# A change to a kernel

A Trainium2 kernel in raw Bass. Each change is traced through the code before it is run; then its result is given, and at the end why.

## The inputs

From the reference program:

~~~python
kernel_name = 'mk_adj_preln_d4_adj_r2_e1b605'
~~~

The reference program's inputs, by name, type and shape:

~~~text
x: float32 [128, 128, 128]
adj: float32 [128, 128]
L0_gnn_Wg0: float32 [128, 128]
L0_gnn_bg0: float32 [128]
L0_gnn_Wg1: float32 [128, 128]
L0_gnn_bg1: float32 [128]
L0_gnn_Wih: float32 [4, 512, 128]
L0_gnn_Whh: float32 [4, 512, 128]
L0_gnn_bih: float32 [4, 512]
L0_gnn_bhh: float32 [4, 512]
L1_gnn_Wqkv: float32 [128, 384]
L1_gnn_Wo: float32 [128, 128]
L2_gnn_W: float32 [3, 128, 128]
L2_gnn_bias: float32 [128]
L3_gnn_W_lin: float32 [128, 128]
L3_gnn_W_val: float32 [128, 128]
L3_gnn_a: float32 [4, 32]
L3_gnn_W_out: float32 [128, 128]
L3_gnn_src: int32 [256]
L3_gnn_dst: int32 [256]
~~~

## The kernel

This version passes the check below. Parts that the changes do not touch are left out, as marked.

~~~python
from contextlib import ExitStack
import concourse.bass as bass
from concourse import mybir
F32 = mybir.dt.float32
F32R = mybir.dt.float32r
I32 = mybir.dt.int32
ALU = mybir.AluOpType
ACT = mybir.ActivationFunctionType
AXX = mybir.AxisListType.X
P = 128
EPS = 1e-5
LOG_EPS = 1e-8
NEG = -1e30
CUT = -3e38
SLOPE = 0.2
I, F, G, O = range(4)
def sync_names(nc, ctx, names):
    return {n: ctx.enter_context(nc.semaphore(n)) for n in names.split()}
def four_layers(nc, x_in, adj, adjT, Wg0, bg0, Wg1, bg1, WihT, WhhT, bihT, bhhT, WqkvT, Wo, W2, bias2,
                WlvT, a_col, WoutT, src_row, src_col, dst_row, dst_col, out):
    B = x_in.shape[0]
    T = C = P
    SKIPS = WihT.shape[1] // (4 * P)
    HEADS = a_col.shape[1]
    DH = C // HEADS
    E = src_row.shape[1]
    EC = E // P
    NB = 16
    TURNS = B // NB
    with ExitStack() as ctx:
        def sb(name, shape, dt=F32):
            return ctx.enter_context(nc.sbuf_tensor(name, shape, dt))
        passed = ctx.enter_context(nc.semaphore("passed"))
        def wait_apart(eng, sem, value):
            eng.wait_ge(sem, value)
            eng.sem_inc(passed, 1)
        def scope():
            stack = ctx.enter_context(ExitStack())
            return stack, lambda name, shape, dt=F32: stack.enter_context(nc.sbuf_tensor(name, shape, dt))
        x = sb("x", [P, B, C])
        ps = ctx.enter_context(nc.psum_tensor("ps", [P, 8, 512], F32))
        ident = sb("ident", [P, P])
# ... lines 43 to 54 left out
        w_lv = sb("w_lv", [P, 2, P])
        w_out = sb("w_out", [P, P])
        a_blk = sb("a_blk", [P, HEADS])
        iota_p = sb("iota_p", [P, EC])
        hot_s = sb("hot_s", [P, E])
        hot_d = sb("hot_d", [P, E])
        hot_sd = sb("hot_sd", [P, E])
        hot_sT = sb("hot_sT", [P, EC, P])
        hot_dT = sb("hot_dT", [P, EC, P])
        same = sb("same", [P, EC, E])
        cut_f = sb("cut_f", [P, E])
        cut_b = sb("cut_b", [P, E])
        log_a = sb("log_a", [P, EC])
        half = sb("half", [P, NB])
        stats = sb("stats", [P, NB, 6])
        mv = sb("mv", [P, NB, 2])
        rstd = sb("rstd", [P, NB])
        hn = sb("hn", [P, NB, C])
# ... lines 73 to 75 left out
        part, tmp = scope()
# ... lines 77 to 98 left out
        S = sync_names(nc, ctx, "ld_x0 ld_x ld_w made pool_link dve_link act_link pe_link")
        with nc.Block() as block:
            @block.sync
            def _(sp):
                sp.dma_start(x[:, 0:NB, :], x_in[0:NB].rearrange("b t c -> t b c")).then_inc(S["ld_x0"], 16)
                for dst, s in ((w_g[:, 0], Wg0), (w_g[:, 1], Wg1), (w_raw[:, 0], WihT),
                               (w_raw[:, 1], WhhT), (b_ih[:], bihT), (b_hh[:], bhhT),
# ... lines 106 to 120 left out
            def _(pool):
                n = [0]
                def link(ins):
                    n[0] += 1
                    ins.then_inc(S["pool_link"], 1)
                    pool.wait_ge(S["pool_link"], n[0])
# ... lines 127 to 146 left out
                link(nc.gpsimd.affine_select(out=a_blk[:], in_=a_blk[:], compare_op=ALU.is_ge, fill=0.0,
                                             base=DH - 1, pattern=[[DH, HEADS]], channel_multiplier=-1))
                nc.gpsimd.memset(log_a[:], 0.0).then_inc(S["made"], 1)
            @block.vector
            def _(dve):
                n = [0]
                def link(ins):
                    n[0] += 1
                    ins.then_inc(S["dve_link"], 1)
                    dve.wait_ge(S["dve_link"], n[0])
# ... lines 157 to 185 left out
                link(nc.vector.tensor_tensor(hot_sd[:], hot_s[:], hot_d[:], ALU.add))
# ... lines 187 to 199 left out
                link(nc.vector.tensor_reduce(rank[:], picked[:], AXX, ALU.add))
                nc.vector.tensor_scalar(rank[:], rank[:], LOG_EPS, None, ALU.add).then_inc(S["made"], 1)
            @block.scalar
            def _(act):
                act.wait_ge(S["made"], 4)
                nc.scalar.activation(log_a[:], rank[:], ACT.Ln).then_inc(S["act_link"], 1)
            @block.tensor
            def _(pe):
# ... lines 208 to 225 left out
        part.close()
        def norm_stats(b0, k, n, done, slot=0):
            for j in range(k, k + n):
                nc.vector.bn_stats(stats[:, slot + j],
                                   x[:, bass.ds(b0 + j, 1), :].rearrange("p a c -> p (a c)")).then_inc(done, 1)
        def norm_aggr(k, n, done):
            for j in range(k, k + n):
                nc.vector.bn_aggr(mv[:, j], stats[:, j]).then_inc(done, 1)
        def norm_apply(b0, k, n, done, slot=0):
            for j in range(k, k + n):
                nc.vector.tensor_scalar(hn[:, slot + j], x[:, bass.ds(b0 + j, 1), :].rearrange("p a c -> p (a c)"),
                                        mv[:, slot + j, 0:1], rstd[:, slot + j:slot + j + 1], ALU.subtract,
                                        ALU.mult).then_inc(done, 1)
        GB = NB // 2
        CH = GB * T // 512
        CB = 512 // T
        hT = tmp0("hT", [P, 2, GB, T])
        u = tmp0("u", [P, 2, GB, C])
        H = tmp0("H", [P, 2, GB, T])
# ... lines 245 to 257 left out
        NS = len(steps)
# ... lines 259 to 261 left out
        TG, TP = gates_before[NS], parts_before[NS]
        TRANSPOSE, U0, A0, U1, A1, STEP = range(6)
        OUT = STEP + NS
        ITEMS = OUT + 1
        BEHIND = 1
        def interleave(engine, item):
            def turn(i, first, last):
                for n in range(ITEMS):
                    item(i, 0, n, not last, not first)
                    if n >= BEHIND:
                        item(i, 1, n - BEHIND, not last, not first)
                    elif not first:
                        item(i - 1, 1, n - BEHIND + ITEMS, True, True)
# ... lines 275 to 280 left out
        def at(buf, p, j, b0, nb, w):
            return buf[:, b0:b0 + nb, j:j + p * (w - 1) + 1:p]
        inner = [not st[2] for st in steps[:-1]]
        def lo_sem(g, k):
            return sa(g, "a_lo" if inner[k] else "a_lo_end")
        def lo_count(i, k):
            kinds = [z == inner[k] for z in inner]
            return i * sum(kinds) + sum(kinds[:k + 1])
        def flat(buf, nb, w):
            return buf[:, 0:nb * w].rearrange("p (b w) -> p b w", b=nb)
# ... lines 291 to 296 left out
        A = [sync_names(nc, ctx, " ".join(f"{n}{g}" for n in
# ... lines 298 to 300 left out
        def sa(g, name):
            return A[g][f"{name}{g}"]
# ... lines 303 to 504 left out
        part, tmp = scope()
        W1 = 4
        QB = NB // W1
# ... lines 508 to 515 left out
        S = sync_names(nc, ctx, "b_stats b_aggr b_var b_rstd b_aff b_hn b_hTp b_hT b_qp b_q b_sp b_s b_max b_e b_pTp "
                                "b_pT b_yp b_y b_op b_inv b_o")
        def bank(g, k):
            return ps[:, 2 * g + k]
        def by4(ap, n=QB):
            return ap.rearrange("p (b t) -> p b t", b=n)
        with nc.Block() as block:
            @block.gpsimd
            def _(pool):
                with pool.Fori(0, TURNS) as i:
                    wait_apart(pool, S["b_aggr"], i * NB + NB)
                    nc.gpsimd.tensor_scalar(rstd[:], mv[:, :, 1], EPS, None, ALU.add).then_inc(S["b_var"], 1)
                    pool.wait_ge(S["b_var"], i + 1)
                    nc.gpsimd.tensor_tensor(rstd[:], rstd[:], half[:], ALU.pow).then_inc(S["b_rstd"], 1)
                    for g in range(W1):
                        wait_apart(pool, S["b_aff"], i * NB + (g + 1) * QB)
                        nc.gpsimd.tensor_scalar(hn[:, g * QB:(g + 1) * QB], hn[:, g * QB:(g + 1) * QB], 0.0, None,
                                                ALU.max).then_inc(S["b_hn"], 1)
            @block.vector
            def _(dve):
                def norm(i, g):
                    norm_stats(i * NB, g * QB, QB, S["b_stats"])
                    wait_apart(dve, S["b_stats"], i * NB + (g + 1) * QB)
                    norm_aggr(g * QB, QB, S["b_aggr"])
# ... lines 540 to 634 left out
        part, tmp = scope()
# ... lines 636 to 638 left out
        S = sync_names(nc, ctx, "c_stats c_aggr c_var c_rstd c_aff c_hn c_xb c_zp c_z0 c_z12 c_op c_o")
        with nc.Block() as block:
            @block.gpsimd
            def _(pool):
                def turn(i, first):
                    wait_apart(pool, S["c_aggr"], i * NB + NB)
                    nc.gpsimd.tensor_scalar(rstd[:], mv[:, :, 1], EPS, None, ALU.add).then_inc(S["c_var"], 1)
                    pool.wait_ge(S["c_var"], i + 1)
                    nc.gpsimd.tensor_tensor(rstd[:], rstd[:], half[:], ALU.pow).then_inc(S["c_rstd"], 1)
                    for g in range(W1):
                        wait_apart(pool, S["c_aff"], i * NB + (g + 1) * QB)
                        nc.gpsimd.tensor_scalar(hn[:, g * QB:(g + 1) * QB], hn[:, g * QB:(g + 1) * QB], 0.0, None,
                                                ALU.max).then_inc(S["c_hn"], 1)
                    for g in range(W1):
                        if not first:
                            pool.wait_ge(S["c_o"], i * W1 - W1 + g + 1)
                        nc.gpsimd.tensor_tensor(xb[:, g * QB:(g + 1) * QB], x[:, bass.ds(i * NB + g * QB, QB), :],
                                                bias2_bc[:].unsqueeze(1).to_broadcast([P, QB, C]),
                                                ALU.add).then_inc(S["c_xb"], 1)
                turn(0, True)
                with pool.Fori(1, TURNS) as i:
                    turn(i, False)
# ... lines 661 to 690 left out
            @block.scalar
            def _(act):
                with act.Fori(0, TURNS) as i:
                    for g in range(W1):
                        act.wait_ge(S["c_zp"], i * W1 + g + 1)
                        nc.scalar.activation(z12[:, g].rearrange("p b k t -> p (b k t)").rearrange(
                            "p (a n) -> p a n", a=2), ps[:, 4 * (g % 2) + 1:4 * (g % 2) + 3],
                                             ACT.Copy).then_inc(S["c_z12"], 1)
            @block.tensor
            def _(pe):
                def turn(i, first):
                    for h in range(2):
                        for g in (2 * h, 2 * h + 1):
# ... lines 704 to 731 left out
        part, tmp = scope()
        SB = P // HEADS
        SUPER = B // SB
        NG = SB // QB
        xq = tmp("xq", [P, 2, QB, C])
        xv = tmp("xv", [P, SB, C])
        rl = tmp("rl", [P, 2, 2, 512])
        lr = tmp("lr", [P, 2, QB, E])
        hT3 = tmp("hT3", [P, 2, QB, T])
        lg = tmp("lg", [P, EC, P])
        lgT = tmp("lgT", [P, E])
        fwd = tmp("fwd", [P, E])
        bwd = tmp("bwd", [P, E])
        expT = tmp("expT", [P, E])
        ex = tmp("ex", [P, EC, P])
        att = tmp("att", [P, EC, P])
        va = tmp("va", [P, 2, EC, QB, C])
        y3 = tmp("y3", [P, 2, QB, T])
        S = sync_names(nc, ctx, "d_stats d_aggr d_var d_rstd d_aff d_hn d_hTp d_hT d_xp d_xq d_xv d_zp d_rl d_lr d_lgp d_lg "
                                "d_lgTp d_lgT d_fb d_m d_sub d_exp d_exTp d_ex d_denp d_att d_vp d_va d_yp d_y "
                                "d_op d_o d_st")
        LGB = 7
        with nc.Block() as block:
            @block.gpsimd
            def _(pool):
                with pool.Fori(0, B // NB) as i:
                    wait_apart(pool, S["d_aggr"], i * NB + NB)
                    nc.gpsimd.tensor_scalar(rstd[:], mv[:, :, 1], EPS, None, ALU.add).then_inc(S["d_var"], 1)
                    pool.wait_ge(S["d_var"], i + 1)
                    nc.gpsimd.tensor_tensor(rstd[:], rstd[:], half[:], ALU.pow).then_inc(S["d_rstd"], 1)
            @block.sync
            def _(sp):
                with sp.Fori(0, B // QB) as i:
                    sp.wait_ge(S["d_o"], i + 1)
                    sp.dma_start(out[bass.ds(i * QB, QB)].rearrange("b t c -> t b c"),
                                 x[:, bass.ds(i * QB, QB), :]).then_inc(S["d_st"], 16)
                sp.wait_ge(S["d_st"], 16 * (B // QB))
            @block.vector
            def _(dve):
                with dve.Fori(0, SUPER) as s:
                    for n in range(0, NG, 2):
                        if n % 4 == 0:
                            i = s * (SB // NB) + n // 4
                            norm_stats(i * NB, 0, NB, S["d_stats"])
                            wait_apart(dve, S["d_stats"], i * NB + NB)
                            norm_aggr(0, NB, S["d_aggr"])
                            dve.wait_ge(S["d_rstd"], i + 1)
                            norm_apply(i * NB, 0, NB, S["d_hn"])
                        for g in range(2):
                            dve.wait_ge(S["d_xp"], s * NG + n + g + 1)
                            nc.vector.tensor_copy(xv[:, (n + g) * QB:(n + g + 1) * QB],
                                                  by4(ps[:, 3 * g + 2])).then_inc(S["d_xv"], 1)
                        for g in range(2):
                            for k in range(2):
                                dve.wait_ge(S["d_rl"], (s * NG + n + g) * 2 + k + 1)
                                nc.vector.scalar_tensor_tensor(
                                    lr[:, g, 2 * k:2 * k + 2].rearrange("p b e -> p (b e)"), ps[:, 3 * g + k], SLOPE,
                                    rl[:, g, k], ALU.mult, ALU.add).then_inc(S["d_lr"], 1)
                    dve.wait_ge(S["d_lgp"], s * NG + NG)
                    for c in range(EC):
                        nc.vector.tensor_scalar(lg[:, c], ps[:, LGB, c * P:(c + 1) * P], log_a[:, c:c + 1], None,
                                                ALU.add).then_inc(S["d_lg"], 1)
                    dve.wait_ge(S["d_lgTp"], s + 1)
                    nc.vector.tensor_copy(lgT[:], ps[:, 0, 0:E]).then_inc(S["d_lgT"], 1)
                    dve.wait_ge(S["d_lgT"], s + 1)
                    nc.vector.tensor_tensor_scan(fwd[:], cut_f[:], lgT[:], 0.0, ALU.add, ALU.max).then_inc(S["d_fb"], 1)
                    nc.vector.tensor_tensor_scan(bwd[:, ::-1], cut_b[:, ::-1], lgT[:, ::-1], 0.0, ALU.add,
                                                 ALU.max).then_inc(S["d_fb"], 1)
                    dve.wait_ge(S["d_fb"], 2 * s + 2)
                    nc.vector.tensor_tensor(fwd[:], fwd[:], bwd[:], ALU.max).then_inc(S["d_m"], 1)
                    dve.wait_ge(S["d_m"], s + 1)
                    nc.vector.tensor_tensor(bwd[:], lgT[:], fwd[:], ALU.subtract).then_inc(S["d_sub"], 1)
                    dve.wait_ge(S["d_exTp"], s + 1)
                    nc.vector.tensor_copy(ex[:].rearrange("p c n -> p (c n)"), ps[:, 1, 0:E]).then_inc(S["d_ex"], 1)
                    dve.wait_ge(S["d_denp"], s + 1)
                    nc.vector.reciprocal(att[:].rearrange("p c n -> p (c n)"), ps[:, 2, 0:E]).then_inc(S["d_ex"], 1)
                    dve.wait_ge(S["d_ex"], 2 * s + 2)
                    nc.vector.tensor_tensor(att[:], att[:], ex[:], ALU.mult).then_inc(S["d_att"], 1)
                    dve.wait_ge(S["d_att"], s + 1)
                    for n in range(NG):
                        g = n % 2
                        for c in range(EC):
                            dve.wait_ge(S["d_vp"], (s * NG + n) * EC + c + 1)
                            nc.vector.tensor_tensor(
                                va[:, g, c].rearrange("p b (h d) -> p (b h) d", h=HEADS),
                                ps[:, 3 * g + c].rearrange("p (n d) -> p n d", d=DH),
                                att[:, c, n * QB * HEADS:(n + 1) * QB * HEADS].unsqueeze(2).to_broadcast(
                                    [P, QB * HEADS, DH]), ALU.mult).then_inc(S["d_va"], 1)
                        if n > 0:
                            m = n - 1
                            dve.wait_ge(S["d_op"], s * NG + m + 1)
                            xs = x[:, bass.ds(s * SB + m * QB, QB), :]
                            nc.vector.tensor_tensor(xs, xs, by4(ps[:, 3 * (m % 2) + 2]), ALU.add).then_inc(S["d_o"], 1)
                    dve.wait_ge(S["d_op"], s * NG + NG)
                    xs = x[:, bass.ds(s * SB + (NG - 1) * QB, QB), :]
                    nc.vector.tensor_tensor(xs, xs, by4(ps[:, 3 * ((NG - 1) % 2) + 2]), ALU.add).then_inc(S["d_o"], 1)
            @block.scalar
            def _(act):
                with act.Fori(0, SUPER) as s:
                    for n in range(0, NG, 2):
                        for g in range(2):
                            act.wait_ge(S["d_hTp"], s * NG + n + g + 1)
                            nc.scalar.activation(hT3[:, g], by4(ps[:, 3 * g]), ACT.Relu).then_inc(S["d_hT"], 1)
                        for g in range(2):
                            act.wait_ge(S["d_xp"], s * NG + n + g + 1)
                            nc.scalar.activation(xq[:, g], by4(ps[:, 3 * g + 1]), ACT.Copy).then_inc(S["d_xq"], 1)
                        for g in range(2):
                            for k in range(2):
                                act.wait_ge(S["d_zp"], (s * NG + n + g) * 2 + k + 1)
                                nc.scalar.activation(rl[:, g, k], ps[:, 3 * g + k], ACT.Relu,
                                                     scale=1.0 - SLOPE).then_inc(S["d_rl"], 1)
                    act.wait_ge(S["d_sub"], s + 1)
                    nc.scalar.activation(expT[:], bwd[:], ACT.Exp).then_inc(S["d_exp"], 1)
                    for n in range(NG):
                        g = n % 2
                        act.wait_ge(S["d_yp"], s * NG + n + 1)
                        nc.scalar.activation(y3[:, g], by4(ps[:, 6]), ACT.Copy).then_inc(S["d_y"], 1)
            @block.tensor
            def _(pe):
                def turn(s, first):
                    for h in range(NG // 2):
                        ns = (2 * h, 2 * h + 1)
                        for n in ns:
                            g = n % 2
                            if h > 0:
                                pe.wait_ge(S["d_lr"], (s * NG + n - 1) * 2)
                            elif not first:
                                pe.wait_ge(S["d_o"], s * NG - 2 + g + 1)
                            pe.wait_ge(S["d_hn"], (s * NG + n + 1) * QB)
                            for b in range(QB):
                                ins = nc.tensor.transpose(ps[:, 3 * g, b * T:(b + 1) * T], hn[:, (n % 4) * QB + b],
                                                          ident[:])
                            ins.then_inc(S["d_hTp"], 1)
                        for n in ns:
                            g = n % 2
                            pe.wait_ge(S["d_hT"], s * NG + n + 1)
                            for k in range(2):
                                for b in range(QB):
                                    ins = nc.tensor.matmul(ps[:, 3 * g + 1 + k, b * C:(b + 1) * C], hT3[:, g, b],
                                                           w_lv[:, k], start=True, stop=True)
                            ins.then_inc(S["d_xp"], 1)
                        for n in ns:
                            g = n % 2
                            pe.wait_ge(S["d_xq"], s * NG + n + 1)
                            pe.wait_ge(S["d_xv"], s * NG + n + 1)
                            for k in range(2):
                                for b in range(2):
                                    ins = nc.tensor.matmul(ps[:, 3 * g + k, b * E:(b + 1) * E], xq[:, g, 2 * k + b],
                                                           hot_sd[:], start=True, stop=True)
                                ins.then_inc(S["d_zp"], 1)
                        for n in ns:
                            g = n % 2
                            pe.wait_ge(S["d_lr"], (s * NG + n + 1) * 2)
                            for b in range(QB):
                                for c in range(EC):
                                    col = c * P + (n * QB + b) * HEADS
                                    ins = nc.tensor.matmul(ps[:, LGB, col:col + HEADS],
                                                           lr[:, g, b, c * P:(c + 1) * P], a_blk[:],
                                                           start=True, stop=True)
                            ins.then_inc(S["d_lgp"], 1)
                    pe.wait_ge(S["d_lg"], s * EC + EC)
                    for c in range(EC):
                        ins = nc.tensor.transpose(ps[:, 0, c * P:(c + 1) * P], lg[:, c], ident[:])
                    ins.then_inc(S["d_lgTp"], 1)
                    pe.wait_ge(S["d_exp"], s + 1)
                    for c in range(EC):
                        ins = nc.tensor.transpose(ps[:, 1, c * P:(c + 1) * P], expT[:, c * P:(c + 1) * P], ident[:])
                    ins.then_inc(S["d_exTp"], 1)
                    pe.wait_ge(S["d_ex"], 2 * s + 1)
                    for c in range(EC):
                        for k in range(EC):
                            ins = nc.tensor.matmul(ps[:, 2, c * P:(c + 1) * P], same[:, k, c * P:(c + 1) * P], ex[:, k],
                                                   start=(k == 0), stop=(k == EC - 1))
                    ins.then_inc(S["d_denp"], 1)
                    pe.wait_ge(S["d_att"], s + 1)
                    for n in range(NG + 1):
                        if n < NG:
                            g = n % 2
                            if n >= 2:
                                pe.wait_ge(S["d_va"], (s * NG + n - 1) * EC)
                            for c in range(EC):
                                nc.tensor.matmul(ps[:, 3 * g + c], hot_d[:, c * P:(c + 1) * P],
                                                 xv[:, n * QB:(n + 1) * QB].rearrange("p b c -> p (b c)"),
                                                 start=True, stop=True).then_inc(S["d_vp"], 1)
                        if n > 0:
                            m = n - 1
                            g = m % 2
                            pe.wait_ge(S["d_va"], (s * NG + m + 1) * EC)
                            if m > 0:
                                pe.wait_ge(S["d_y"], s * NG + m)
                            for b in range(QB):
                                for c in range(EC):
                                    ins = nc.tensor.matmul(ps[:, 6, b * T:(b + 1) * T], va[:, g, c, b], hot_sT[:, c],
                                                           start=(c == 0), stop=(c == EC - 1))
                            ins.then_inc(S["d_yp"], 1)
                            pe.wait_ge(S["d_y"], s * NG + m + 1)
                            if m >= 2:
                                pe.wait_ge(S["d_o"], s * NG + m - 1)
                            for b in range(QB):
                                ins = nc.tensor.matmul(ps[:, 3 * g + 2, b * C:(b + 1) * C], y3[:, g, b], w_out[:],
                                                       start=True, stop=True)
                            ins.then_inc(S["d_op"], 1)
                turn(0, True)
                with pe.Fori(1, SUPER) as s:
                    turn(s, False)
def kernel(x, adj, L0_gnn_Wg0, L0_gnn_bg0, L0_gnn_Wg1, L0_gnn_bg1, L0_gnn_Wih, L0_gnn_Whh, L0_gnn_bih, L0_gnn_bhh,
# ... lines 938 to 942 left out
    def lay(a):
        return np.ascontiguousarray(a)
# ... lines 945 to 962 left out
    for name, a in laid.items():
        a = lay(a)
        arrays[f"in_{name}"] = a
        args[name] = nc.dram_tensor(f"in_{name}", a.shape, mybir.dt.from_np(a.dtype), kind="ExternalInput").ap()
    out = nc.dram_tensor("out", x.shape, F32, kind="ExternalOutput").ap()
# ... lines 968 to 970 left out
~~~

## The check

Each version is built for the chip and then run in the instruction-level simulator with its race detector on. The run must end, and the outputs must be finite and agree with the reference within bounds. A version can fail by a data race, a semaphore race, a deadlock, NaN or inf, wrong values, a read of memory that it has not written, or a refusal by the build. The simulator fills memory that was never written with NaN and refuses most reads of bytes that still belong to an earlier tile.

## Change 1, to the kernel above

~~~diff
--- before.py
+++ after.py
@@ -57,8 +57,8 @@
         a_blk = sb("a_blk", [P, HEADS])
         iota_p = sb("iota_p", [P, EC])
         hot_s = sb("hot_s", [P, E])
-        hot_d = sb("hot_d", [P, E])
-        hot_sd = sb("hot_sd", [P, E])
+        hot_d = sb("hot_d", [P, E], F32R)
+        hot_sd = sb("hot_sd", [P, E], F32R)
         hot_sT = sb("hot_sT", [P, EC, P])
         hot_dT = sb("hot_dT", [P, EC, P])
         same = sb("same", [P, EC, E])
@@ -183,7 +183,7 @@
                 link(nc.vector.tensor_copy(w_vo[:], ps[:, 3, P:2 * P]))
                 link(nc.vector.tensor_scalar(hot_s[:], srt[:, 0], iota_p[:, 0:1], None, ALU.is_equal))
                 link(nc.vector.tensor_scalar(hot_d[:], srt[:, 1], iota_p[:, 0:1], None, ALU.is_equal))
-                link(nc.vector.tensor_tensor(hot_sd[:], hot_s[:], hot_d[:], ALU.add))
+                link(nc.vector.tensor_tensor(hot_sd[:], hot_s[:], hot_d[:].bitcast(F32), ALU.add))
                 nc.vector.memset(is_less[:], 0.0).then_inc(S["made"], 1)
                 for c in range(EC):
                     link(nc.vector.tensor_scalar(hot_sT[:, c], iota_e[:, 0:P], srt_col[:, c, 0:1], None, ALU.is_equal))
@@ -730,210 +730,273 @@
                     turn(i, False)
         part.close()
         part, tmp = scope()
-        SB = P // HEADS
-        SUPER = B // SB
-        NG = SB // QB
-        xq = tmp("xq", [P, 2, QB, C])
-        xv = tmp("xv", [P, SB, C])
-        rl = tmp("rl", [P, 2, 2, 512])
-        lr = tmp("lr", [P, 2, QB, E])
-        hT3 = tmp("hT3", [P, 2, QB, T])
-        lg = tmp("lg", [P, EC, P])
-        lgT = tmp("lgT", [P, E])
-        fwd = tmp("fwd", [P, E])
-        bwd = tmp("bwd", [P, E])
-        expT = tmp("expT", [P, E])
-        ex = tmp("ex", [P, EC, P])
-        att = tmp("att", [P, EC, P])
-        va = tmp("va", [P, 2, EC, QB, C])
-        y3 = tmp("y3", [P, 2, QB, T])
-        S = sync_names(nc, ctx, "d_stats d_aggr d_var d_rstd d_aff d_hn d_hTp d_hT d_xp d_xq d_xv d_zp d_rl d_lr d_lgp d_lg "
-                                "d_lgTp d_lgT d_fb d_m d_sub d_exp d_exTp d_ex d_denp d_att d_vp d_va d_yp d_y "
-                                "d_op d_o d_st")
-        LGB = 7
+        NG = B // QB
+        GH = QB * HEADS
+        BH = B * HEADS // P
+        xv = tmp("xv", [P, B, C])
+        hT3 = tmp("hT3", [P, QB, T])
+        xq_hi = tmp("xq_hi", [P, QB, C], F32R)
+        xq_lo = tmp("xq_lo", [P, QB, C], F32R)
+        rl = tmp("rl", [P, 2, 512])
+        lr = tmp("lr", [P, QB, E])
+        lg = tmp("lg", [P, EC, B * HEADS])
+        S = sync_names(nc, ctx, "d_stats d_aggr d_var d_rstd d_hn d_hTp d_hT d_xp d_xqh d_xql d_xv d_zp d_rl d_lr "
+                                "d_lgp d_lg")
         with nc.Block() as block:
+            def steps_of(engine, step):
+                step(0, False, True, True, True)
+                step(1, True, True, True, True)
+                with engine.Fori(2, NG - 3) as n:
+                    step(n, True, True, True, True)
+                for n in range(NG - 3, NG):
+                    step(n, True, n + 1 < NG, n + 2 < NG, n + 3 < NG)
             @block.gpsimd
             def _(pool):
-                with pool.Fori(0, B // NB) as i:
-                    wait_apart(pool, S["d_aggr"], i * NB + NB)
-                    nc.gpsimd.tensor_scalar(rstd[:], mv[:, :, 1], EPS, None, ALU.add).then_inc(S["d_var"], 1)
-                    pool.wait_ge(S["d_var"], i + 1)
-                    nc.gpsimd.tensor_tensor(rstd[:], rstd[:], half[:], ALU.pow).then_inc(S["d_rstd"], 1)
+                with pool.Fori(0, NG) as n:
+                    wait_apart(pool, S["d_aggr"], n * QB + QB)
+                    nc.gpsimd.tensor_scalar(rstd[:, 0:QB], mv[:, 0:QB, 1], EPS, None, ALU.add).then_inc(S["d_var"], 1)
+                    pool.wait_ge(S["d_var"], n + 1)
+                    nc.gpsimd.tensor_tensor(rstd[:, 0:QB], rstd[:, 0:QB], half[:, 0:QB], ALU.pow).then_inc(
+                        S["d_rstd"], 1)
+            @block.vector
+            def _(dve):
+                def norm_sums(n):
+                    norm_stats(n * QB, 0, QB, S["d_stats"])
+                    wait_apart(dve, S["d_stats"], n * QB + QB)
+                    norm_aggr(0, QB, S["d_aggr"])
+                def step(n, _before, has1, has2, has3):
+                    dve.wait_ge(S["d_xqh"], n + 1)
+                    nc.vector.tensor_tensor(xq_lo[:], by4(ps[:, 1]), xq_hi[:].bitcast(F32), ALU.subtract).then_inc(
+                        S["d_xql"], 1)
+                    if has2:
+                        dve.wait_ge(S["d_hTp"], n + 2)
+                        dve.wait_ge(S["d_rstd"], n + 3)
+                        norm_apply((n + 2) * QB, 0, QB, S["d_hn"])
+                    if has3:
+                        norm_sums(n + 3)
+                    for k in range(2):
+                        dve.wait_ge(S["d_rl"], n * 2 + k + 1)
+                        nc.vector.scalar_tensor_tensor(
+                            lr[:, 2 * k:2 * k + 2].rearrange("p b e -> p (b e)"), ps[:, 3 + k], SLOPE, rl[:, k],
+                            ALU.mult, ALU.add).then_inc(S["d_lr"], 1)
+                    if _before:
+                        add_log(n - 1)
+                def add_log(n):
+                    dve.wait_ge(S["d_lgp"], n + 1)
+                    nc.vector.tensor_tensor(lg[:, :, bass.ds(n * GH, GH)],
+                                            ps[:, 5, 0:EC * GH].rearrange("p (c m) -> p c m", c=EC),
+                                            log_a[:].unsqueeze(2).to_broadcast([P, EC, GH]), ALU.add).then_inc(
+                                                S["d_lg"], 1)
+                norm_sums(0)
+                dve.wait_ge(S["d_rstd"], 1)
+                norm_apply(0, 0, QB, S["d_hn"])
+                norm_sums(1)
+                dve.wait_ge(S["d_hTp"], 1)
+                dve.wait_ge(S["d_rstd"], 2)
+                norm_apply(QB, 0, QB, S["d_hn"])
+                norm_sums(2)
+                steps_of(dve, step)
+                add_log(NG - 1)
+            @block.scalar
+            def _(act):
+                def relu_hT(n):
+                    act.wait_ge(S["d_hTp"], n + 1)
+                    nc.scalar.activation(hT3[:], by4(ps[:, 0]), ACT.Relu).then_inc(S["d_hT"], 1)
+                def step(n, _before, has1, has2, has3):
+                    act.wait_ge(S["d_xp"], n + 1)
+                    nc.scalar.activation(xq_hi[:], by4(ps[:, 1]), ACT.Copy).then_inc(S["d_xqh"], 1)
+                    nc.scalar.activation(xv[:, bass.ds(n * QB, QB), :], by4(ps[:, 2]), ACT.Copy).then_inc(
+                        S["d_xv"], 1)
+                    if has1:
+                        relu_hT(n + 1)
+                    for k in range(2):
+                        act.wait_ge(S["d_zp"], n * 2 + k + 1)
+                        if k == 0 and _before:
+                            act.wait_ge(S["d_lr"], n * 2)
+                        nc.scalar.activation(rl[:, k], ps[:, 3 + k], ACT.Relu, scale=1.0 - SLOPE).then_inc(
+                            S["d_rl"], 1)
+                relu_hT(0)
+                steps_of(act, step)
+            @block.tensor
+            def _(pe):
+                def transpose(n):
+                    pe.wait_ge(S["d_hn"], n * QB + QB)
+                    for b in range(QB):
+                        ins = nc.tensor.transpose(ps[:, 0, b * T:(b + 1) * T], hn[:, b], ident[:])
+                    ins.then_inc(S["d_hTp"], 1)
+                def logits(n, before=True):
+                    if before:
+                        pe.wait_ge(S["d_lg"], n)
+                    pe.wait_ge(S["d_lr"], n * 2 + 2)
+                    for b in range(QB):
+                        for c in range(EC):
+                            col = c * GH + b * HEADS
+                            ins = nc.tensor.matmul(ps[:, 5, col:col + HEADS], lr[:, b, c * P:(c + 1) * P], a_blk[:],
+                                                   start=True, stop=True)
+                    ins.then_inc(S["d_lgp"], 1)
+                def step(n, before, has1, has2, has3):
+                    pe.wait_ge(S["d_hT"], n + 1)
+                    if before:
+                        pe.wait_ge(S["d_xv"], n)
+                    for k in range(2):
+                        for b in range(QB):
+                            ins = nc.tensor.matmul(ps[:, 1 + k, b * C:(b + 1) * C], hT3[:, b], w_lv[:, k],
+                                                   start=True, stop=True)
+                    ins.then_inc(S["d_xp"], 1)
+                    if before:
+                        logits(n - 1, not (isinstance(n, int) and n == 1))
+                    if has1:
+                        transpose(n + 1)
+                    pe.wait_ge(S["d_xqh"], n + 1)
+                    pe.wait_ge(S["d_xql"], n + 1)
+                    for k in range(2):
+                        for b in range(2):
+                            dst = ps[:, 3 + k, b * E:(b + 1) * E]
+                            nc.tensor.matmul(dst, xq_hi[:, 2 * k + b], hot_sd[:], start=True, stop=False)
+                            ins = nc.tensor.matmul(dst, xq_lo[:, 2 * k + b], hot_sd[:], start=False, stop=True)
+                        ins.then_inc(S["d_zp"], 1)
+                transpose(0)
+                steps_of(pe, step)
+                logits(NG - 1)
+        fwd = tmp("fwd", [P, BH, E])
+        bwd = tmp("bwd", [P, BH, E])
+        expT = tmp("expT", [P, BH, E])
+        ex = tmp("ex", [P, EC, B * HEADS])
+        att = tmp("att", [P, EC, B * HEADS])
+        xv_hi = tmp("xv_hi", [P, QB * C], F32R)
+        xv_lo = tmp("xv_lo", [P, QB * C], F32R)
+        va = tmp("va", [P, EC, QB, C])
+        y3 = tmp("y3", [P, QB, T])
+        S = sync_names(nc, ctx, "e_lgTp e_fb e_m e_sub e_exp e_exTp e_ex e_denp e_inv e_att e_xvh e_xvl e_vp e_va "
+                                "e_yp e_y e_op e_o e_st")
+        with nc.Block() as block:
             @block.sync
             def _(sp):
-                with sp.Fori(0, B // QB) as i:
-                    sp.wait_ge(S["d_o"], i + 1)
-                    sp.dma_start(out[bass.ds(i * QB, QB)].rearrange("b t c -> t b c"),
-                                 x[:, bass.ds(i * QB, QB), :]).then_inc(S["d_st"], 16)
-                sp.wait_ge(S["d_st"], 16 * (B // QB))
+                with sp.Fori(0, NG) as n:
+                    sp.wait_ge(S["e_o"], n + 1)
+                    sp.dma_start(out[bass.ds(n * QB, QB)].rearrange("b t c -> t b c"),
+                                 x[:, bass.ds(n * QB, QB), :]).then_inc(S["e_st"], 16)
+                sp.wait_ge(S["e_st"], 16 * NG)
+            @block.gpsimd
+            def _(pool):
+                def low_values(n):
+                    pool.wait_ge(S["e_xvh"], n + 1)
+                    nc.gpsimd.tensor_tensor(xv_lo[:], xv[:, bass.ds(n * QB, QB), :].rearrange("p b c -> p (b c)"),
+                                            xv_hi[:].bitcast(F32), ALU.subtract).then_inc(S["e_xvl"], 1)
+                with pool.Fori(0, NG) as n:
+                    low_values(n)
             @block.vector
             def _(dve):
-                with dve.Fori(0, SUPER) as s:
-                    for n in range(0, NG, 2):
-                        if n % 4 == 0:
-                            i = s * (SB // NB) + n // 4
-                            norm_stats(i * NB, 0, NB, S["d_stats"])
-                            wait_apart(dve, S["d_stats"], i * NB + NB)
-                            norm_aggr(0, NB, S["d_aggr"])
-                            dve.wait_ge(S["d_rstd"], i + 1)
-                            norm_apply(i * NB, 0, NB, S["d_hn"])
-                        for g in range(2):
-                            dve.wait_ge(S["d_xp"], s * NG + n + g + 1)
-                            nc.vector.tensor_copy(xv[:, (n + g) * QB:(n + g + 1) * QB],
-                                                  by4(ps[:, 3 * g + 2])).then_inc(S["d_xv"], 1)
-                        for g in range(2):
-                            for k in range(2):
-                                dve.wait_ge(S["d_rl"], (s * NG + n + g) * 2 + k + 1)
-                                nc.vector.scalar_tensor_tensor(
-                                    lr[:, g, 2 * k:2 * k + 2].rearrange("p b e -> p (b e)"), ps[:, 3 * g + k], SLOPE,
-                                    rl[:, g, k], ALU.mult, ALU.add).then_inc(S["d_lr"], 1)
-                    dve.wait_ge(S["d_lgp"], s * NG + NG)
+                for s in range(BH):
+                    src = ps[:, s, 0:E]
+                    dve.wait_ge(S["e_lgTp"], s + 1)
+                    nc.vector.tensor_tensor_scan(fwd[:, s], cut_f[:], src, 0.0, ALU.add, ALU.max).then_inc(
+                        S["e_fb"], 1)
+                    nc.vector.tensor_tensor_scan(bwd[:, s, ::-1], cut_b[:, ::-1], src[:, ::-1], 0.0, ALU.add,
+                                                 ALU.max).then_inc(S["e_fb"], 1)
+                    dve.wait_ge(S["e_fb"], 2 * s + 2)
+                    nc.vector.tensor_tensor(fwd[:, s], fwd[:, s], bwd[:, s], ALU.max).then_inc(S["e_m"], 1)
+                    dve.wait_ge(S["e_m"], s + 1)
+                    nc.vector.tensor_tensor(bwd[:, s], src, fwd[:, s], ALU.subtract).then_inc(S["e_sub"], 1)
+                for c in range(EC):
+                    dve.wait_ge(S["e_exTp"], BH)
+                    nc.vector.tensor_copy(ex[:, c], ps[:, 4 + c]).then_inc(S["e_ex"], 1)
+                for c in range(EC):
+                    dve.wait_ge(S["e_denp"], c + 1)
+                    nc.vector.reciprocal(att[:, c], ps[:, 6 + c]).then_inc(S["e_inv"], 1)
+                for c in range(EC):
+                    dve.wait_ge(S["e_inv"], c + 1)
+                    nc.vector.tensor_tensor(att[:, c], att[:, c], ex[:, c], ALU.mult).then_inc(S["e_att"], 1)
+                dve.wait_ge(S["e_att"], EC)
+                def weigh(n):
                     for c in range(EC):
-                        nc.vector.tensor_scalar(lg[:, c], ps[:, LGB, c * P:(c + 1) * P], log_a[:, c:c + 1], None,
-                                                ALU.add).then_inc(S["d_lg"], 1)
-                    dve.wait_ge(S["d_lgTp"], s + 1)
-                    nc.vector.tensor_copy(lgT[:], ps[:, 0, 0:E]).then_inc(S["d_lgT"], 1)
-                    dve.wait_ge(S["d_lgT"], s + 1)
-                    nc.vector.tensor_tensor_scan(fwd[:], cut_f[:], lgT[:], 0.0, ALU.add, ALU.max).then_inc(S["d_fb"], 1)
-                    nc.vector.tensor_tensor_scan(bwd[:, ::-1], cut_b[:, ::-1], lgT[:, ::-1], 0.0, ALU.add,
-                                                 ALU.max).then_inc(S["d_fb"], 1)
-                    dve.wait_ge(S["d_fb"], 2 * s + 2)
-                    nc.vector.tensor_tensor(fwd[:], fwd[:], bwd[:], ALU.max).then_inc(S["d_m"], 1)
-                    dve.wait_ge(S["d_m"], s + 1)
-                    nc.vector.tensor_tensor(bwd[:], lgT[:], fwd[:], ALU.subtract).then_inc(S["d_sub"], 1)
-                    dve.wait_ge(S["d_exTp"], s + 1)
-                    nc.vector.tensor_copy(ex[:].rearrange("p c n -> p (c n)"), ps[:, 1, 0:E]).then_inc(S["d_ex"], 1)
-                    dve.wait_ge(S["d_denp"], s + 1)
-                    nc.vector.reciprocal(att[:].rearrange("p c n -> p (c n)"), ps[:, 2, 0:E]).then_inc(S["d_ex"], 1)
-                    dve.wait_ge(S["d_ex"], 2 * s + 2)
-                    nc.vector.tensor_tensor(att[:], att[:], ex[:], ALU.mult).then_inc(S["d_att"], 1)
-                    dve.wait_ge(S["d_att"], s + 1)
-                    for n in range(NG):
-                        g = n % 2
-                        for c in range(EC):
-                            dve.wait_ge(S["d_vp"], (s * NG + n) * EC + c + 1)
-                            nc.vector.tensor_tensor(
-                                va[:, g, c].rearrange("p b (h d) -> p (b h) d", h=HEADS),
-                                ps[:, 3 * g + c].rearrange("p (n d) -> p n d", d=DH),
-                                att[:, c, n * QB * HEADS:(n + 1) * QB * HEADS].unsqueeze(2).to_broadcast(
-                                    [P, QB * HEADS, DH]), ALU.mult).then_inc(S["d_va"], 1)
-                        if n > 0:
-                            m = n - 1
-                            dve.wait_ge(S["d_op"], s * NG + m + 1)
-                            xs = x[:, bass.ds(s * SB + m * QB, QB), :]
-                            nc.vector.tensor_tensor(xs, xs, by4(ps[:, 3 * (m % 2) + 2]), ALU.add).then_inc(S["d_o"], 1)
-                    dve.wait_ge(S["d_op"], s * NG + NG)
-                    xs = x[:, bass.ds(s * SB + (NG - 1) * QB, QB), :]
-                    nc.vector.tensor_tensor(xs, xs, by4(ps[:, 3 * ((NG - 1) % 2) + 2]), ALU.add).then_inc(S["d_o"], 1)
+                        dve.wait_ge(S["e_vp"], n * EC + c + 1)
+                        nc.vector.tensor_tensor(
+                            va[:, c].rearrange("p b (h d) -> p (b h) d", h=HEADS),
+                            ps[:, c].rearrange("p (n d) -> p n d", d=DH),
+                            att[:, c, bass.ds(n * GH, GH)].unsqueeze(2).to_broadcast([P, GH, DH]),
+                            ALU.mult).then_inc(S["e_va"], 1)
+                def finish(n):
+                    xs = x[:, bass.ds(n * QB, QB), :]
+                    dve.wait_ge(S["e_op"], n + 1)
+                    nc.vector.tensor_tensor(xs, xs, by4(ps[:, 7]), ALU.add).then_inc(S["e_o"], 1)
+                weigh(0)
+                with dve.Fori(0, NG - 1) as n:
+                    weigh(n + 1)
+                    finish(n)
+                finish(NG - 1)
             @block.scalar
             def _(act):
-                with act.Fori(0, SUPER) as s:
-                    for n in range(0, NG, 2):
-                        for g in range(2):
-                            act.wait_ge(S["d_hTp"], s * NG + n + g + 1)
-                            nc.scalar.activation(hT3[:, g], by4(ps[:, 3 * g]), ACT.Relu).then_inc(S["d_hT"], 1)
-                        for g in range(2):
-                            act.wait_ge(S["d_xp"], s * NG + n + g + 1)
-                            nc.scalar.activation(xq[:, g], by4(ps[:, 3 * g + 1]), ACT.Copy).then_inc(S["d_xq"], 1)
-                        for g in range(2):
-                            for k in range(2):
-                                act.wait_ge(S["d_zp"], (s * NG + n + g) * 2 + k + 1)
-                                nc.scalar.activation(rl[:, g, k], ps[:, 3 * g + k], ACT.Relu,
-                                                     scale=1.0 - SLOPE).then_inc(S["d_rl"], 1)
-                    act.wait_ge(S["d_sub"], s + 1)
-                    nc.scalar.activation(expT[:], bwd[:], ACT.Exp).then_inc(S["d_exp"], 1)
-                    for n in range(NG):
-                        g = n % 2
-                        act.wait_ge(S["d_yp"], s * NG + n + 1)
-                        nc.scalar.activation(y3[:, g], by4(ps[:, 6]), ACT.Copy).then_inc(S["d_y"], 1)
+                def high_values(n, before):
+                    if before:
+                        act.wait_ge(S["e_vp"], n * EC)
+                        act.wait_ge(S["e_xvl"], n)
+                    nc.scalar.activation(xv_hi[:], xv[:, bass.ds(n * QB, QB), :].rearrange("p b c -> p (b c)"),
+                                         ACT.Copy).then_inc(S["e_xvh"], 1)
+                def copy_y(n):
+                    act.wait_ge(S["e_yp"], n + 1)
+                    nc.scalar.activation(y3[:], by4(ps[:, 6]), ACT.Copy).then_inc(S["e_y"], 1)
+                high_values(0, False)
+                for s in range(BH):
+                    act.wait_ge(S["e_sub"], s + 1)
+                    nc.scalar.activation(expT[:, s], bwd[:, s], ACT.Exp).then_inc(S["e_exp"], 1)
+                high_values(1, True)
+                with act.Fori(0, NG - 2) as n:
+                    copy_y(n)
+                    high_values(n + 2, True)
+                copy_y(NG - 2)
+                copy_y(NG - 1)
             @block.tensor
             def _(pe):
-                def turn(s, first):
-                    for h in range(NG // 2):
-                        ns = (2 * h, 2 * h + 1)
-                        for n in ns:
-                            g = n % 2
-                            if h > 0:
-                                pe.wait_ge(S["d_lr"], (s * NG + n - 1) * 2)
-                            elif not first:
-                                pe.wait_ge(S["d_o"], s * NG - 2 + g + 1)
-                            pe.wait_ge(S["d_hn"], (s * NG + n + 1) * QB)
-                            for b in range(QB):
-                                ins = nc.tensor.transpose(ps[:, 3 * g, b * T:(b + 1) * T], hn[:, (n % 4) * QB + b],
-                                                          ident[:])
-                            ins.then_inc(S["d_hTp"], 1)
-                        for n in ns:
-                            g = n % 2
-                            pe.wait_ge(S["d_hT"], s * NG + n + 1)
-                            for k in range(2):
-                                for b in range(QB):
-                                    ins = nc.tensor.matmul(ps[:, 3 * g + 1 + k, b * C:(b + 1) * C], hT3[:, g, b],
-                                                           w_lv[:, k], start=True, stop=True)
-                            ins.then_inc(S["d_xp"], 1)
-                        for n in ns:
-                            g = n % 2
-                            pe.wait_ge(S["d_xq"], s * NG + n + 1)
-                            pe.wait_ge(S["d_xv"], s * NG + n + 1)
-                            for k in range(2):
-                                for b in range(2):
-                                    ins = nc.tensor.matmul(ps[:, 3 * g + k, b * E:(b + 1) * E], xq[:, g, 2 * k + b],
-                                                           hot_sd[:], start=True, stop=True)
-                                ins.then_inc(S["d_zp"], 1)
-                        for n in ns:
-                            g = n % 2
-                            pe.wait_ge(S["d_lr"], (s * NG + n + 1) * 2)
-                            for b in range(QB):
-                                for c in range(EC):
-                                    col = c * P + (n * QB + b) * HEADS
-                                    ins = nc.tensor.matmul(ps[:, LGB, col:col + HEADS],
-                                                           lr[:, g, b, c * P:(c + 1) * P], a_blk[:],
-                                                           start=True, stop=True)
-                            ins.then_inc(S["d_lgp"], 1)
-                    pe.wait_ge(S["d_lg"], s * EC + EC)
+                for s in range(BH):
                     for c in range(EC):
-                        ins = nc.tensor.transpose(ps[:, 0, c * P:(c + 1) * P], lg[:, c], ident[:])
-                    ins.then_inc(S["d_lgTp"], 1)
-                    pe.wait_ge(S["d_exp"], s + 1)
+                        ins = nc.tensor.transpose(ps[:, s, c * P:(c + 1) * P],
+                                                  lg[:, c, s * P:(s + 1) * P], ident[:])
+                    ins.then_inc(S["e_lgTp"], 1)
+                for s in range(BH):
+                    pe.wait_ge(S["e_exp"], s + 1)
                     for c in range(EC):
-                        ins = nc.tensor.transpose(ps[:, 1, c * P:(c + 1) * P], expT[:, c * P:(c + 1) * P], ident[:])
-                    ins.then_inc(S["d_exTp"], 1)
-                    pe.wait_ge(S["d_ex"], 2 * s + 1)
+                        ins = nc.tensor.transpose(ps[:, 4 + c, s * P:(s + 1) * P], expT[:, s, c * P:(c + 1) * P],
+                                                  ident[:])
+                    ins.then_inc(S["e_exTp"], 1)
+                pe.wait_ge(S["e_ex"], EC)
+                for c in range(EC):
+                    for k in range(EC):
+                        ins = nc.tensor.matmul(ps[:, 6 + c], same[:, k, c * P:(c + 1) * P], ex[:, k],
+                                               start=(k == 0), stop=(k == EC - 1))
+                    ins.then_inc(S["e_denp"], 1)
+                def values(n):
+                    pe.wait_ge(S["e_xvh"], n + 1)
+                    pe.wait_ge(S["e_xvl"], n + 1)
                     for c in range(EC):
-                        for k in range(EC):
-                            ins = nc.tensor.matmul(ps[:, 2, c * P:(c + 1) * P], same[:, k, c * P:(c + 1) * P], ex[:, k],
-                                                   start=(k == 0), stop=(k == EC - 1))
-                    ins.then_inc(S["d_denp"], 1)
-                    pe.wait_ge(S["d_att"], s + 1)
-                    for n in range(NG + 1):
-                        if n < NG:
-                            g = n % 2
-                            if n >= 2:
-                                pe.wait_ge(S["d_va"], (s * NG + n - 1) * EC)
-                            for c in range(EC):
-                                nc.tensor.matmul(ps[:, 3 * g + c], hot_d[:, c * P:(c + 1) * P],
-                                                 xv[:, n * QB:(n + 1) * QB].rearrange("p b c -> p (b c)"),
-                                                 start=True, stop=True).then_inc(S["d_vp"], 1)
-                        if n > 0:
-                            m = n - 1
-                            g = m % 2
-                            pe.wait_ge(S["d_va"], (s * NG + m + 1) * EC)
-                            if m > 0:
-                                pe.wait_ge(S["d_y"], s * NG + m)
-                            for b in range(QB):
-                                for c in range(EC):
-                                    ins = nc.tensor.matmul(ps[:, 6, b * T:(b + 1) * T], va[:, g, c, b], hot_sT[:, c],
-                                                           start=(c == 0), stop=(c == EC - 1))
-                            ins.then_inc(S["d_yp"], 1)
-                            pe.wait_ge(S["d_y"], s * NG + m + 1)
-                            if m >= 2:
-                                pe.wait_ge(S["d_o"], s * NG + m - 1)
-                            for b in range(QB):
-                                ins = nc.tensor.matmul(ps[:, 3 * g + 2, b * C:(b + 1) * C], y3[:, g, b], w_out[:],
-                                                       start=True, stop=True)
-                            ins.then_inc(S["d_op"], 1)
-                turn(0, True)
-                with pe.Fori(1, SUPER) as s:
-                    turn(s, False)
+                        nc.tensor.matmul(ps[:, c], hot_d[:, c * P:(c + 1) * P], xv_hi[:], start=True, stop=False)
+                        nc.tensor.matmul(ps[:, c], hot_d[:, c * P:(c + 1) * P], xv_lo[:], start=False,
+                                         stop=True).then_inc(S["e_vp"], 1)
+                def aggregate(n):
+                    pe.wait_ge(S["e_va"], n * EC + EC)
+                    for b in range(QB):
+                        for c in range(EC):
+                            ins = nc.tensor.matmul(ps[:, 6, b * T:(b + 1) * T], va[:, c, b], hot_sT[:, c],
+                                                   start=(c == 0), stop=(c == EC - 1))
+                    ins.then_inc(S["e_yp"], 1)
+                def project(n, before):
+                    pe.wait_ge(S["e_y"], n + 1)
+                    if before:
+                        pe.wait_ge(S["e_o"], n)
+                    for b in range(QB):
+                        ins = nc.tensor.matmul(ps[:, 7, b * C:(b + 1) * C], y3[:, b], w_out[:], start=True, stop=True)
+                    ins.then_inc(S["e_op"], 1)
+                values(0)
+                pe.wait_ge(S["e_att"], EC)
+                aggregate(0)
+                values(1)
+                project(0, False)
+                with pe.Fori(1, NG - 1) as n:
+                    aggregate(n)
+                    values(n + 1)
+                    project(n, True)
+                aggregate(NG - 1)
+                project(NG - 1, True)
 def kernel(x, adj, L0_gnn_Wg0, L0_gnn_bg0, L0_gnn_Wg1, L0_gnn_bg1, L0_gnn_Wih, L0_gnn_Whh, L0_gnn_bih, L0_gnn_bhh,
            L1_gnn_Wqkv, L1_gnn_Wo, L2_gnn_W, L2_gnn_bias, L3_gnn_W_lin, L3_gnn_W_val, L3_gnn_a, L3_gnn_W_out,
            L3_gnn_src, L3_gnn_dst):
~~~

### Trace

1. The diff, hunk by hunk.
   - `hot_d` and `hot_sd` become F32R, with shapes unchanged.
   - The sum that makes `hot_sd` reads `hot_d[:].bitcast(F32)`.
   - The phase is split into two Blocks. The first uses `d_` semaphores, banks 0 to 5, one-slot `hT3`, `xq_hi`, `xq_lo`, `rl`, `lr`, and full-batch `xv` and `lg`.
   - The second uses `e_` semaphores, all eight banks, `fwd`, `bwd`, `expT` [P, BH, E], full-width `ex` and `att`, one-slot `xv_hi`, `xv_lo`, `va`, `y3`, and the output DMA.

2. Shapes. One 512-wide bank holds two E-wide halves, so E = 256 and EC = 2. `by4` on 512 columns with C = 128 gives QB = 4. `ex[:, c]` has B*HEADS columns and is copied from `ps[:, 4 + c]`, which has 512, so the code needs B*HEADS = 512 and BH = 4. `B` is bound by `B = x_in.shape[0]` in `four_layers`; what is passed for `x_in` is set in `kernel`, partly left out. B = 64, HEADS = 8 fits (NG = 16, GH = 32, DH = 16), and is used below.

3. Operand types. Does a reader see F32R beside F32? Z pairs `xq_hi`/`xq_lo` with `hot_sd`, and values pairs `hot_d` with `xv_hi`/`xv_lo`; all are F32R. Elementwise readers use bitcasts. The one-hot entries 0, 1 and 2 survive reduced precision. The high copy is subtracted from the full value and the residue is multiplied too, so precision loss is only in the residue. The Trainium skill does not give the F32R rounding width. Any other users of `hot_d` in the setup would be in lines left out.

4. Engine legality. GpSimd touches `rstd`, `mv`, `half`, `xv`, `xv_hi` and `xv_lo`, all SBUF. Vector instructions that read PSUM have one PSUM tensor each: `xq_lo` (bank 1), `lr` (3+k), `add_log` (bank 5), the scans and the subtract (bank s), the copy into `ex` (4+c), the reciprocal (6+c), `weigh` and `finish`. The Trainium skill's PSUM page forbids two PSUM tensor inputs; none has two. All PSUM outputs are fp32 matmuls or transposes.

5. Normalisation pipeline. DVE runs sums(0), apply(0), sums(1), apply(1), sums(2), then step n does apply(n+2) and sums(n+3). Does `hn` get overwritten early? apply(1) waits `d_hTp` 1; step 0 waits `d_hTp` 2 before apply(2); step 13 waits 15 before apply(15). Each covers the previous transpose.
   Can Pool rewrite `rstd` too soon? Pool trip n+1 needs `d_aggr` (n+2)*4, incremented by aggregates queued behind apply(n) on the strictly FIFO Vector engine. `mv` is rewritten only after `d_rstd` of the former group. Sums run 0, 1, 2 and then 3 to 15, sixteen groups matching Pool's NG trips.

6. PE banks 0 to 2. transpose(n+1) writes bank 0 after `d_hT` n+1, so relu_hT(n) has read it. Step n writes banks 1 and 2 after `d_xv` n; the `xq_hi` read came earlier on ACT, and the DVE read of bank 1 is covered by `d_xql` n, waited on in step n-1. While DVE reads bank 1 for `xq_lo`, ACT has moved to bank 2, since DVE waits `d_xqh`. `hT3` is rewritten after `d_hTp` n+2, a transpose behind the matmuls that read it. The tensor-engine page states that matmuls complete in program order, which carries that inference.

7. `xq_hi`, `xq_lo`. Trip n writes them after `d_xp` n+1, whose matmuls follow the Z matmuls of n-1. The earlier DVE read of `xq_hi` is behind `d_xql` n. Both slots are free.

8. Banks 3 to 5. Z(n) writes banks 3 and 4 after logits(n-1), which waits `d_lr` 2n, so ACT and DVE are both finished there. Within a trip, DVE reads bank 3 after `d_rl` 2n+1 while ACT reads bank 4. `rl` waits `d_lr` 2n. `lr(n)` follows `d_rl`, which follows Z(n), which follows logits(n-1). Bank 5: logits(n) waits `d_lg` n, and add_log(n-1) is the n-th increment. Logits(0) correctly has none to wait for.

9. Does the first Block cycle? Trip 0: PE does transpose(0), the projection, transpose(1), then waits xqh 1 and xql 1. ACT supplies the first after `d_xp` 1; DVE supplies the second after its prologue, which needs of PE only `d_hTp` 1. Then DVE waits `d_hTp` 2, and transpose(1) needs `d_hn` 8 from the prologue. Trip 1: logits(0) needs `d_lr` 2, produced before add_log. Middle trip 8: DVE's add_log(7) waits `d_lgp` 8, issued by PE before Z(8). Tail: at 13, `has2` holds and `has3` does not; at 15, neither `has1` nor `has2`. The last logits waits `d_lg` 15, from add_log(14) in trip 15. The chain ends.

10. Accumulation. In bank 3+k, column half b = 0 completes both matmuls before b = 1 starts, so the later clear of the bits harms no open group. Values use a whole bank per group. Aggregates and denominators are sequential too. `lg` columns are global b*HEADS, and slice `s*P` matches the former block's columns.

11. Softmax in the second Block. Banks 0 to 3 receive the logit transposes; the scans wait `e_lgTp` s+1. `bwd` is rewritten only after `e_m` s+1, hence after the max read it. Exp transposes go to banks 4 and 5, denominators to 6 and 7. Reciprocal of bank 6 waits `e_denp` 1 while PE writes 7. The multiply waits `e_inv` c+1. Reverse PSUM reads stay inside 0:E.

12. Are banks reused too early? values(0) overwrites banks 0 and 1 after PE has waited `e_exp` 4, which follows `e_sub` 4 and so also the subtracts of `s = 0` and `s = 1`, the last earlier DVE reads of them. aggregate(0) writes bank 6 after `e_att` 2, beyond both reciprocals; project(0) on bank 7 is behind the same wait.

13. Value loop slots. `high_values(n)` waits `e_vp` 2n and `e_xvl` n, so PE and Pool are done with `xv_hi`; `xv_lo` then follows `e_xvh` n+1. values(n+1) overwrites banks 0 and 1 after aggregate(n) waited `e_va` 2n+2. weigh(n+1) waits `e_vp` from values(n+1), behind aggregate(n)'s reads of `va`. `y3` waits `e_yp` n+1, behind project(n-1). Bank 6 is guarded by `e_y` n in project(n-1); bank 7 by `e_o` n.

14. Second-Block progress. ACT trip 0 does copy_y(0), then high_values(2), waiting `e_vp` 4 from values(1), issued before project(0). PE trip 1 needs `e_va` 4, `e_xvh` 3, `e_xvl` 3, `e_y` 2 and `e_o` 1; DVE's weigh(1), finish(0), ACT's high_values(2), copy_y(1) and Pool's low_values(2) supply them without needing project(1). Middle trip 8 needs `e_xvh` 10, issued in ACT trip 7. The last: ACT reaches high_values(15), PE values(15), DVE weigh(15), then finish(15). The store waits 16*16.

15. Space. With B = 64, `xv` is 32 KiB and the remaining new tensors about 48 KiB beside a 32 KiB `x`; ample under about 208 KiB. Were B 128, `x` and `xv` would take 128 KiB and the margin could be thin; the full total cannot be formed.

16. Forecast. No uncovered reuse, missing increment or bad bank overlap emerges. The riskiest new access is the single `xv_hi`/`xv_lo` slot, closed by `act.wait_ge(S["e_vp"], n * EC)` with `e_xvl` n. Residual risk lies in F32R rules and unseen users of `hot_d`. The version is expected to pass.

Verdict before the run: it passes the check (chance of passing: 82 in 100).

### Result

The version passed the check.

## Why change 1 passed

A near version failed with a data race:

~~~text
PsumBankConflict: PSUM bank conflict (core 0): PE WRITE(ps) and the earlier DVE READ(ps) both use PSUM bank 5, partitions 0-31, and nothing orders them: the earlier instruction is DVE instruction #2470 and engine PE is only synchronized with DVE instructions through #2469.
Prior Instruction I-5769 : DVE TensorTensor out=[dt.float32@lg_set:R[DVE_tmp_5776][[1024, 128], [512, 2], [1, 16]]] in=[dt.float32@ps_set+2560:[[4096, 128], [1, 32]], dt.float32@log_a_set:[[2, 128], [1, 2], [0, 16]]] op=AluOpType.add  update:S[d_lg]++1
[cut]
~~~

From that version to this one (the hunks that bear on the fault; 4 others are left out):

~~~diff
--- before.py
+++ after.py
@@ -746,5 +746,6 @@
             def steps_of(engine, step):
                 step(0, False, True, True, True)
-                with engine.Fori(1, NG - 3) as n:
+                step(1, True, True, True, True)
+                with engine.Fori(2, NG - 3) as n:
                     step(n, True, True, True, True)
                 for n in range(NG - 3, NG):
@@ -824,5 +825,7 @@
                         ins = nc.tensor.transpose(ps[:, 0, b * T:(b + 1) * T], hn[:, b], ident[:])
                     ins.then_inc(S["d_hTp"], 1)
-                def logits(n):
+                def logits(n, before=True):
+                    if before:
+                        pe.wait_ge(S["d_lg"], n)
                     pe.wait_ge(S["d_lr"], n * 2 + 2)
                     for b in range(QB):
@@ -842,5 +845,5 @@
                     ins.then_inc(S["d_xp"], 1)
                     if before:
-                        logits(n - 1)
+                        logits(n - 1, not (isinstance(n, int) and n == 1))
                     if has1:
                         transpose(n + 1)
@@ -855,5 +858,4 @@
                 transpose(0)
                 steps_of(pe, step)
-                pe.wait_ge(S["d_lg"], NG - 1)
                 logits(NG - 1)
         fwd = tmp("fwd", [P, BH, E])
@@ -887,5 +889,5 @@
             def _(dve):
                 for s in range(BH):
-                    src = ps[:, s // 2, (s % 2) * E:(s % 2 + 1) * E]
+                    src = ps[:, s, 0:E]
                     dve.wait_ge(S["e_lgTp"], s + 1)
                     nc.vector.tensor_tensor_scan(fwd[:, s], cut_f[:], src, 0.0, ALU.add, ALU.max).then_inc(
@@ -955,5 +957,5 @@
                     pe.wait_ge(S["e_exp"], s + 1)
                     for c in range(EC):
-                        ins = nc.tensor.transpose(ps[:, 2 + c, s * P:(s + 1) * P], expT[:, s, c * P:(c + 1) * P],
+                        ins = nc.tensor.transpose(ps[:, 4 + c, s * P:(s + 1) * P], expT[:, s, c * P:(c + 1) * P],
                                                   ident[:])
                     ins.then_inc(S["e_exTp"], 1)
~~~

PSUM bank 5 was the easiest place to break. `logits(n)` rewrites columns that `add_log(n - 1)` reads. In a DVE step, `add_log(n - 1)` follows the second `lr` instruction of step n, so `pe.wait_ge(S["d_lr"], n * 2 + 2)` stops one DVE instruction short of it. The added `pe.wait_ge(S["d_lg"], n)` covers exactly that read. For n = 0 there is no earlier read, hence the peeled `step(1, ...)` and the `isinstance` flag.

The near version had a `d_lg` wait only before the final `logits(NG - 1)`. Its message names the TensorTensor that increments `d_lg`, reading `ps_set+2560`, which is 5 * 512, with PE synchronized through #2469 and the read at #2470. #2469 is likely the second `lr` write. The trip is not named.

The deciding rule is the message's and the PSUM skill page's: two engines on one bank and quadrant need a semaphore between them.

The near version also packed logit transposes two to a bank through `s // 2`, so PE could write `s = 1` beside DVE's scan of `s = 0`. One bank per `s` removes that; its separate effect is not run. The passing version's `pe.wait_ge(S["e_att"], EC)` repeats an order that `e_va` already gives `aggregate(0)`.

On a chip. No chip run of this version is shown, and a pass in the simulator leaves that open.

The trace in hindsight. The forecast was right. Step 8 decided it: `d_lg` n before bank 5 is rewritten. Step 11 closed the logit banks.
Step 2 guessed from left-out lines: "B = 64, HEADS = 8 fits (NG = 16, GH = 32, DH = 16)". The message shows 512 columns and GH = 16, so with QB = 4, HEADS = 4, B = 128, NG = 32, DH = 32.
Step 5: "sixteen groups" is 32; the last apply is in step 29, waiting 31.
Step 9: "The last logits waits `d_lg` 15" is 31; the tail is 29 to 31.
Step 14: "16*16" is 16*32, and the last value group is 31.
Step 15: "`xv` is 32 KiB" and `x` likewise are 64 KiB each; its 128 KiB alternative was the real case. The pass settles space and the build's acceptance of F32R.

To carry over. When a PSUM bank becomes single-slot between PE and DVE, find the DVE reader's place in its queue and check that PE's wait counts that reader, not the instruction just before it.
